# A change to a kernel

A Trainium2 kernel in raw Bass. Each change is traced through the code before it is run; then its result is given, and at the end why.

## The inputs

From the reference program:

~~~python
kernel_name = 'mk_gnn_preln_d2_gnn_r8_4f0a23'
~~~

The reference program's inputs, by name, type and shape:

~~~text
x: float32 [12500, 128]
src: int32 [212500]
dst: int32 [212500]
edge_attr_128: float32 [212500, 128]
L0_gnn_W1: float32 [256, 256]
L0_gnn_b1: float32 [256]
L0_gnn_gamma: float32 [256]
L0_gnn_beta: float32 [256]
L0_gnn_prelu_a: float32 [1]
L0_gnn_W2: float32 [256, 128]
L0_gnn_b2: float32 [128]
~~~

## The kernel

This version passes the check below. Parts that the changes do not touch are left out, as marked.

~~~python
from contextlib import ExitStack
import concourse.bass as bass
from concourse import mybir
F32 = mybir.dt.float32
F32R = mybir.dt.float32r
BF16 = mybir.dt.bfloat16
I32 = mybir.dt.int32
ALU = mybir.AluOpType
ACT = mybir.ActivationFunctionType
AX_X = mybir.AxisListType.X
P = 128
T = 6
R = 3
W = 56
RING = 6
SPLIT = 4
SW = P + 2
NT = 2
POS = 12
STEP_AT = (0, 6)
SUB_DVE = 2
EPS = 1e-5
PAD = -(1 << 20)
def gnn_kernel(nc, x, src, dst, attr, W1, b1, gamma, beta, prelu_a, W2, b2, table, x1_dram, out):
    N, H = x.shape
    E = attr.shape[0]
    F = W1.shape[1]
    assert H == P and F == 2 * P and W1.shape[0] == 2 * P
    GE = T * P
    CE = R * GE
    NC = -(-E // CE)
    NG = -(-E // GE)
    LAST = E - (NC - 1) * CE
    LAST_G = E - (NG - 1) * GE
    LAST_DMAS = (LAST_G >= T) + (LAST_G % T > 0)
    NK = -(-N // (NT * P))
    NTILES = NK * NT
    NPAD = NTILES * P + 64
    TAIL = N - (NTILES - 1) * P
    SE, SREST = E // P, E % P
    assert NC <= P and POS % RING == 0 and POS % SPLIT == 0 and 0 < TAIL <= P and NT == 2
    SAFE = 4
    G_END = NG // POS - 1
    K_END, K_ALL = NK // 2, -(-NK // 2) + 2
    ALL = max(-(-(NG + 6) // POS), K_ALL + 1)
    assert SAFE < G_END <= K_END and K_END > SAFE
    def groups_for(i, s):
        return (i + 1) * POS + 3 * s
    NEED_A = 2 * NT * P * R // POS
    NEED_B = P
    assert all(NEED_A * (g // R) - NEED_B >= NT * P * (k + 1)
               for k in range(NK) for g in range(groups_for(k // 2, k % 2), NG)), "node steps are too early"
    with ExitStack() as ctx:
        def sb(name, shape, dt=F32):
            return ctx.enter_context(nc.sbuf_tensor(name, shape, dt))
        def bank(name):
            return ctx.enter_context(nc.psum_tensor(name, [P, 512], F32))
        def sem(name):
            return ctx.enter_context(nc.semaphore(name))
        acc = sb("acc", [P, NPAD])
        cnt = sb("cnt", [1, NPAD])
# ... lines 62 to 66 left out
        fw = sb("fw", [W, 2, SW])
# ... lines 68 to 75 left out
        ident = sb("ident", [P, P])
# ... lines 77 to 80 left out
        zeros = sb("zeros", [P, NT * P])
# ... lines 82 to 84 left out
        bias = sb("bias", [P, F + P])
# ... lines 86 to 89 left out
        gbn = sb("gbn", [P, 2, 2])
        slope = sb("slope", [P, 2])
        w2n = sb("w2n", [P, 2, P])
        deg_is = sb("deg_is", [P, NTILES])
        stats = sb("stats", [P, 3, NT, 6])
        mv = sb("mv", [P, 3, NT, 2])
        sd = sb("sd", [P, 3, NT])
        rstd = sb("rstd", [P, 3, NT])
        nb = sb("nb", [P, 3, NT])
        cnt1 = sb("cnt1", [P, NT])
        cnt_any = sb("cnt_any", [P, NT])
        inv_cnt = sb("inv_cnt", [P, NT])
        cnt_sd = sb("cnt_sd", [P, NT])
        inv_sd = sb("inv_sd", [P, NT])
        cnt_row = sb("cnt_row", [1, NT * P])
        hTc = sb("hTc", [P, NT * P + NT])
        x1 = sb("x1", [P, 2, NT, P])
        h2 = sb("h2", [P, 2, NT, P])
# ... lines 108 to 113 left out
        def part(at, a, b):
            return work[:, at * P:at * P + a * b].rearrange("p (a b) -> p a b", a=a)
        xa = [part(NT * u, NT, P) for u in range(2)]
        xb = [part(4 + NT * u, NT, P) for u in range(2)]
        agg = [part(8 + NT * u, NT, P) for u in range(2)]
        hb = part(12, NT, P)
        pre = part(14, NT, F)
        mid = part(18, NT, F)
        midn = part(22, NT, F)
        pos = part(26, 2 * NT, P)
        neg = part(30, 2 * NT, P)
        p_sum = [bank(f"p_sum{i}") for i in range(2)]
        p_win = bank("p_win")
        p_hT = bank("p_hT")
        p_pre = bank("p_pre")
        p_agg = bank("p_agg")
        p_mT = bank("p_mT")
        p_out = bank("p_out")
        s_fill = sem("raw_filled")
        s_raw = sem("raw_in")
        s_first = sem("first_row_in")
# ... lines 135 to 149 left out
        s_win = [sem(f"window{l}_ready") for l in range(2)]
        s_add = [sem(f"window{l}_added") for l in range(2)]
# ... lines 152 to 160 left out
        s_gr = [sem(f"general{l}_rows_in") for l in range(2)]
        s_gt = [sem(f"general{l}_turned") for l in range(2)]
        s_ga = [sem(f"general{l}_added") for l in range(2)]
        STEP_SEMS = ("agg clear stat0 var sd rstd0 nb h hTp hT pre prec any cnt midc stat1 midv msd rstd1 midn mT pn "
                     "out x1c stat2 x1v x1sd rstd2 scale2 x1nb h2").split()
        def step_sems(tag):
            S = {name: sem(f"{tag}_{name}") for name in STEP_SEMS}
            for name in ("xa_in", "xb_in", "x1_stored", "h2_stored"):
                S[name] = [sem(f"{tag}_{name}{u}") for u in range(2)]
            return S
        def result_sems(tag):
            S = {name: sem(f"{tag}_{name}") for name in ("moved", "turned", "added")}
            for name in ("x1_in", "stored"):
                S[name] = [sem(f"{tag}_{name}{u}") for u in range(2)]
            return S
        block = ctx.enter_context(nc.Block())
        def wait(eng, s, value):
            if not isinstance(value, int) or value > 0:
                eng.wait_ge(s, value)
        def turns(eng, turn, safe, end, total):
            for i in range(safe):
                turn(i)
            with eng.Fori(safe, end) as i:
                turn(i)
            for i in range(end, total):
                turn(i)
        def run(eng, group_ops, step_ops, S):
            late = POS if group_ops else 0
            def turn(i):
                for p in range(POS):
                    for lag, f in sorted(group_ops, key=lambda o: -o[0]):
                        gi, gp = i + (p - lag) // POS, (p - lag) % POS
                        if not isinstance(gi, int) or 0 <= gi * POS + gp < NG:
                            f(gi, gp)
                    for lag, f in sorted(step_ops, key=lambda o: -o[0]):
                        for s in range(2):
                            back, rest = divmod(p - STEP_AT[s] - lag - late, POS)
                            ki = i + back
                            if rest == 0 and (not isinstance(ki, int) or 0 <= 2 * ki + s < NK):
                                f(S, ki, s)
            if min([lag for lag, f in group_ops + step_ops]) < 0:
                turn(-1)
            if group_ops:
                turns(eng, turn, SAFE, G_END, ALL)
            else:
                turns(eng, turn, SAFE, K_END, K_ALL)
        def slot_steps(u):
            return (NK - u + 1) // 2
        def pass_over(eng, S):
            eng.wait_ge(S["h2"], NK)
            eng.wait_ge(S["clear"], NK)
            for u in range(2):
                eng.wait_ge(S["x1_stored"][u], 16 * slot_steps(u))
                eng.wait_ge(S["h2_stored"][u], 16 * slot_steps(u))
        def result_over(eng, S):
            for u in range(2):
                eng.wait_ge(S["stored"][u], 16 * (slot_steps(u) + (NT - 1 if u == (NK - 1) % 2 else 0)))
        def general(eng):
            eng.wait_ge(s_flag, 1)
            return eng.value_load(flag[0:1, 0:1], min_val=0, max_val=1)
        def node_rows(dram, k):
            return dram[bass.ds(k * (NT * P), NT * P)].rearrange("(j p) h -> p j h", p=P)
# ... lines 223 to 227 left out
        def _(sp):
# ... lines 229 to 255 left out
            def load_x(into, landed, freed):
                def f(S, i, s):
                    k = 2 * i + s
                    if isinstance(k, int) and k == 0:
                        sp.wait_ge(s_source, 1)
                    wait(sp, S[freed], k - 1)
                    if isinstance(k, int) and k == NK - 1:
                        for j in range(NT):
                            n, m = (k * NT + j) * P, P if j < NT - 1 else TAIL
                            sp.dma_start(into[s][0:m, j], x[n:n + m]).then_inc(S[landed][s], 16)
                    else:
                        sp.dma_start(into[s], node_rows(x, k)).then_inc(S[landed][s], 16)
                return f
            def store_nodes(S, i, s):
                k = 2 * i + s
                sp.wait_ge(S["h2"], k + 1)
                sp.dma_start(node_rows(table, k), h2[:, s]).then_inc(S["h2_stored"][s], 16)
                sp.dma_start(node_rows(x1_dram, k), x1[:, s]).then_inc(S["x1_stored"][s], 16)
            step_ops = [(0, load_x(xa, "xa_in", "h")), (12, load_x(xb, "xb_in", "x1c")), (22, store_nodes)]
            run(sp, [(-4, load_rows)], step_ops, S1)
            def slow_tiles(layer):
                def slow_tile(t, n):
                    sp.wait_ge(s_ga[layer], t + 1)
                    sp.dma_start(slow_dst[0:1, 0:n], dst[bass.ds(t * P, n)].rearrange("(a e) -> a e", a=1)).then_inc(s_gd[layer], 16)
                    if layer == 0:
                        sp.dma_start(rows[0:n, 0, 0, :], attr[bass.ds(t * P, n)]).then_inc(s_gr[0], 16)
                    else:
                        sp.dma_start(slow_src[0:n, :], src[bass.ds(t * P, n)].rearrange("(e a) -> e a", a=1)).then_inc(s_gi, 16)
                with sp.Fori(0, SE) as t:
                    slow_tile(t, P)
                if SREST:
                    slow_tile(SE, SREST)
# ... lines 288 to 293 left out
            def load_x1(S, i, s):
                k = 2 * i + s
                wait(sp, S["added"], k - 1)
                sp.dma_start(xb[s], node_rows(x1_dram, k)).then_inc(S["x1_in"][s], 16)
# ... lines 298 to 314 left out
        def _(pool):
            pool.memset(ident[:], 0.0).then_inc(s_ident, 1)
            pool.wait_ge(s_ident, 1)
            pool.affine_select(out=ident[:], in_=ident[:], compare_op=ALU.not_equal, fill=1.0, base=0,
                               pattern=[[-1, P]], channel_multiplier=1).then_inc(s_ident, 1)
            pool.iota(need_i[:], pattern=[[0, R]], base=-NEED_B, channel_multiplier=NEED_A)
            pool.iota(iota_i[:], pattern=[[1, W]], base=0, channel_multiplier=0).then_inc(s_iota, 1)
            pool.memset(zeros[:], 0.0)
            pool.memset(acc[:], 0.0).then_inc(s_acc0, 1)
            def lower(i, p):
                g = i * POS + p
                pool.wait_ge(s_hi, g + 1)
                pool.tensor_tensor(split[:, p % SPLIT, 1, SUB_DVE:T, 0:P], rows[:, p % RING, SUB_DVE:T],
                                   split[:, p % SPLIT, 0, SUB_DVE:T, 0:P].bitcast(F32), ALU.subtract).then_inc(s_lo_p, 1)
            def move_agg(S, i, s):
                k = 2 * i + s
                if S is S1:
                    n = groups_for(i, s)
                    pool.wait_ge(s_add[0], 2 * (min(n, NG) if isinstance(n, int) else n))
                wait(pool, S["pre"], k - 1)
                wait(pool, S["hTp"], k)
                nodes = acc[:, bass.ds(k * (NT * P), NT * P)]
                pool.tensor_copy(agg[s].rearrange("p j h -> p (j h)"), nodes)
                pool.tensor_copy(cnt_row[:], cnt[0:1, bass.ds(k * (NT * P), NT * P)]).then_inc(S["agg"], 1)
                pool.wait_ge(S["agg"], k + 1)
                pool.nop(nofuse=True)
                pool.tensor_copy(nodes, zeros[:]).then_inc(S["clear"], 1)
            step_ops = [(6, move_agg)]
            run(pool, [(1, lower)], step_ops, S1)
            with pool.If(general(pool) > 0):
                pass_over(pool, S1)
                pool.wait_ge(s_final[0], 1)
                run(pool, [], step_ops, S2)
                pass_over(pool, S2)
            pass_over(pool, S1)
            def gather(i, p):
                g, slot = i * POS + p, p % RING
                pool.wait_ge(s_index, g + 1)
                wait(pool, s_win[1], g - RING + 1)
                pool.nop(nofuse=True)
                for t in range(T):
                    pool.indirect_dma_start(rows[:, slot, t], None, table,
                                            bass.IndirectOffsetOnAxis(ap=index[:, slot, t:t + 1], axis=0)).then_inc(s_rows[1][slot], 16)
            run(pool, [(0, gather)], [], None)
            with pool.If(general(pool) > 0):
                def slow_tile(t, n):
                    pool.wait_ge(s_gi, 16 * t + 16)
                    pool.nop(nofuse=True)
                    pool.indirect_dma_start(rows[0:n, 0, 0, :], None, table,
                                            bass.IndirectOffsetOnAxis(ap=slow_src[0:n, 0:1], axis=0)).then_inc(s_gr[1], 16)
                with pool.Fori(0, SE) as t:
                    slow_tile(t, P)
                if SREST:
                    slow_tile(SE, SREST)
        @block.scalar
        def _(act):
# ... lines 371 to 378 left out
            def upper(i, p):
                g = i * POS + p
                act.wait_ge(s_rows[0][p % RING], (i * (POS // RING) + p // RING) * 16 + (16 * LAST_DMAS if isinstance(g, int) and g == NG - 1 else 16))
                wait(act, s_sum, g - SPLIT + 1)
                act.copy(split[:, p % SPLIT, 0, :, 0:P], rows[:, p % RING]).then_inc(s_hi, 1)
            def copy_sums(i, p):
                g = i * POS + p
                act.wait_ge(s_sum, g + 1)
                wait(act, s_win[0], g - 1)
                act.copy(fw[:, p % 2], p_sum[p % 2][0:W, 0:SW]).then_inc(s_fw, 1)
            def x_sd(S, i, s):
                k = 2 * i + s
                act.wait_ge(S["var"], k + 1)
                wait(act, S["rstd0"], k)
                act.activation(sd[:, 0], mv[:, 0, :, 1], ACT.Sqrt, bias=eps[:, 0:1]).then_inc(S["sd"], 1)
            def norm_x(S, i, s):
                k = 2 * i + s
                act.wait_ge(S["nb"], k + 1)
                wait(act, S["hTp"], k)
                for j in range(NT):
                    last = act.activation(hb[:, j], xa[s][:, j], ACT.Relu, scale=rstd[:, 0, j:j + 1], bias=nb[:, 0, j:j + 1])
                last.then_inc(S["h"], 1)
            def copy_hT(S, i, s):
                k = 2 * i + s
                act.wait_ge(S["hTp"], k + 1)
                wait(act, S["pre"], k)
                wait(act, S["any"], k)
                act.copy(hTc[:], p_hT[:, 0:NT * P + NT]).then_inc(S["hT"], 1)
            def copy_pre(S, i, s):
                k = 2 * i + s
                act.wait_ge(S["pre"], k + 1)
                wait(act, S["midc"], k)
                act.copy(pre, p_pre[:, :].rearrange("p (j f) -> p j f", j=NT)).then_inc(S["prec"], 1)
            def mid_sd(S, i, s):
                k = 2 * i + s
                act.wait_ge(S["midv"], k + 1)
                wait(act, S["midn"], k)
                act.activation(cnt_sd[:], cnt1[:], ACT.Sqrt)
                act.activation(sd[:, 1], mv[:, 1, :, 1], ACT.Sqrt, bias=eps[:, 0:1]).then_inc(S["msd"], 1)
            def relus(S, i, s):
                k = 2 * i + s
                act.wait_ge(S["mT"], k + 1)
                wait(act, S["out"], k)
                for a in range(2):
                    t = p_mT[:, a * NT * P:(a + 1) * NT * P].rearrange("p (j h) -> p j h", j=NT)
                    act.activation(pos[:, a * NT:(a + 1) * NT], t, ACT.Relu, scale=gb[:, 0, a:a + 1], bias=gb[:, 1, a:a + 1])
                    last = act.activation(neg[:, a * NT:(a + 1) * NT], t, ACT.Relu, scale=gbn[:, 0, a:a + 1], bias=gbn[:, 1, a:a + 1])
                last.then_inc(S["pn"], 1)
            def x1_sd(S, i, s):
                k = 2 * i + s
                act.wait_ge(S["x1v"], k + 1)
                wait(act, S["rstd2"], k)
                act.activation(sd[:, 2], mv[:, 2, :, 1], ACT.Sqrt, bias=eps[:, 0:1]).then_inc(S["x1sd"], 1)
            def norm_x1(S, i, s):
                k = 2 * i + s
                act.wait_ge(S["x1nb"], k + 1)
                wait(act, S["h2_stored"][s], i * 16)
                for j in range(NT):
                    last = act.activation(h2[:, s, j], x1[:, s, j], ACT.Relu, scale=rstd[:, 2, j:j + 1], bias=nb[:, 2, j:j + 1])
                last.then_inc(S["h2"], 1)
            step_ops = [(4, x_sd), (6, norm_x), (8, copy_hT), (10, copy_pre), (12, mid_sd), (15, relus), (19, x1_sd), (21, norm_x1)]
            act.wait_ge(s_ones, 1)
            act.wait_ge(s_gbn, 1)
            run(act, [(0, upper), (3, copy_sums)], step_ops, S1)
# ... lines 443 to 448 left out
            def copy_index(i, p):
                slot = p % RING
                wait(act, s_rows[1][slot], (i * (POS // RING) + p // RING) * (16 * T))
                act.copy(index[:, slot], source[:, bass.ds(i * POS + p, 1), :].rearrange("p g t -> p (g t)")).then_inc(s_index, 1)
            def move_sums(S, i, s):
                k = 2 * i + s
                if S is R1:
                    n = groups_for(i, s)
                    act.wait_ge(s_add[1], min(n, NG) if isinstance(n, int) else n)
                wait(act, S["turned"], k - 1)
                act.copy(agg[s].rearrange("p j h -> p (j h)"), acc[:, bass.ds(k * (NT * P), NT * P)]).then_inc(S["moved"], 1)
# ... lines 460 to 462 left out
                run(act, [], [(3, move_sums)], R2)
        @block.tensor
        def _(pe):
            banks = [p_hT, p_pre, p_agg, p_mT, p_out]
            def turn_raw():
                for rt in range(R * T):
                    r, t = rt // T, rt % T
                    v = rawf[0:NC, r * GE:(r + 1) * GE].rearrange("c (p t) -> c t p", t=T)[:, t, :]
                    last = pe.transpose(banks[rt // 4][:, (rt % 4) * P:(rt % 4) * P + NC], v, ident[0:NC, 0:NC])
                last.then_inc(s_turned, 1)
# ... lines 473 to 495 left out
            def turn_window(i, p):
                g = i * POS + p
                pe.wait_ge(s_fw, g + 1)
                wait(pe, s_add[0], 2 * g)
                pe.nop(nofuse=True)
                pe.transpose(p_win[:, 0:W], fw[:, p % 2, 0:P], ident[0:W, 0:W])
                pe.transpose(p_win[0:2, 64:64 + W], fw[:, p % 2, P:SW], ident[0:W, 0:W]).then_inc(s_win[0], 1)
            def turn_h(S, i, s):
                k = 2 * i + s
                pe.wait_ge(S["h"], k + 1)
                pe.wait_ge(S["agg"], k + 1)
                wait(pe, S["hT"], k)
                for j in range(NT):
                    pe.transpose(p_hT[:, j * P:(j + 1) * P], hb[:, j], ident[:])
                for j in range(NT):
                    last = pe.matmul(p_hT[:, NT * P + j:NT * P + j + 1], cnt_row[0:1, j * P:(j + 1) * P], ones[0:1, 0:1], start=True, stop=True)
                last.then_inc(S["hTp"], 1)
            def linear1(S, i, s):
                k = 2 * i + s
                pe.wait_ge(S["hT"], k + 1)
                wait(pe, S["prec"], k)
                wait(pe, S["midc"], k)
                for j in range(NT):
                    o = p_pre[:, j * F:(j + 1) * F]
                    pe.matmul(o, ones_b[:, :], bias_parts[:, 0:F], start=True, stop=False)
                    pe.matmul(o, hTc[:, j * P:(j + 1) * P], w1[:, 0], start=False, stop=True)
                    last = pe.matmul(p_agg[:, j * F:(j + 1) * F], agg[s][:, j], w1[:, 1], start=True, stop=True)
                last.then_inc(S["pre"], 1)
            def turn_mid(S, i, s):
                k = 2 * i + s
                pe.wait_ge(S["midn"], k + 1)
                wait(pe, S["pn"], k)
                for a in range(2):
                    for j in range(NT):
                        last = pe.transpose(p_mT[:, (a * NT + j) * P:(a * NT + j + 1) * P], midn[:, j, a * P:(a + 1) * P], ident[:])
                last.then_inc(S["mT"], 1)
            def linear2(S, i, s):
                k = 2 * i + s
                pe.wait_ge(S["pn"], k + 1)
                wait(pe, S["x1c"], k)
                for j in range(NT):
                    o = p_out[:, j * P:(j + 1) * P]
                    pe.matmul(o, ones_b[:, :], bias_parts[:, F:F + P], start=True, stop=False)
                    for a in range(2):
                        pe.matmul(o, pos[:, a * NT + j], w2[:, a], start=False, stop=False)
                        last = pe.matmul(o, neg[:, a * NT + j], w2n[:, a], start=False, stop=(a == 1))
                last.then_inc(S["out"], 1)
            step_ops = [(7, turn_h), (9, linear1), (14, turn_mid), (17, linear2)]
            def general_sums(layer):
                def slow_tile(t, n):
                    pe.wait_ge(s_gr[layer], 16 * t + 16)
                    pe.wait_ge(s_ga[layer], t + 1)
                    pe.transpose(p_win[:, 0:n], rows[0:n, 0, 0, :], ident[0:n, 0:n]).then_inc(s_gt[layer], 1)
                with pe.Fori(0, SE) as t:
                    slow_tile(t, P)
                if SREST:
                    slow_tile(SE, SREST)
# ... lines 553 to 568 left out
            def turn_sums(S, i, s):
                k = 2 * i + s
                pe.wait_ge(S["moved"], k + 1)
                wait(pe, S["added"], k - 1)
                for j in range(NT):
                    last = pe.transpose((p_hT, p_mT)[s][:, j * P:(j + 1) * P], agg[s][:, j], ident[:])
                last.then_inc(S["turned"], 1)
# ... lines 576 to 580 left out
        def _(dve):
            links = [0]
            def link(ins):
                links[0] += 1
                ins.then_inc(s_chain, 1)
                dve.wait_ge(s_chain, links[0])
# ... lines 587 to 607 left out
            link(dve.scalar_tensor_tensor(out=inside, in0=rawf, scalar=float(W), in1=inside, op0=ALU.is_lt, op1=ALU.mult))
            dve.tensor_reduce(good[:], inside, AX_X, ALU.add).then_inc(s_good, 1)
            def take_turned(into):
                v = into[:].rearrange("p (c r) t -> p c (r t)", r=R)
                for b, bank_ in enumerate((p_hT, p_pre, p_agg, p_mT, p_out)):
                    n = min(4, R * T - 4 * b)
                    last = dve.tensor_copy(v[:, :, 4 * b:4 * b + n].rearrange("p c t -> p t c"),
                                           bank_[:, :].rearrange("p (t c) -> p t c", c=P)[:, 0:n, 0:NC])
                return last
# ... lines 617 to 643 left out
            def one_hot(layer):
                used = s_sum if layer == 0 else s_win[1]
                def f(i, p):
                    g = i * POS + p
                    wait(dve, used, g - SPLIT + 1)
                    dve.tensor_tensor(hot[:, p % SPLIT], local[:, bass.ds(g, 1), :].rearrange("p g t -> p (g t)").to_broadcast([P, T, W]),
                                      iota[:].rearrange("p (a w) -> p a w", a=1).to_broadcast([P, T, W]), ALU.is_equal).then_inc(s_hot[layer], 1)
                return f
            def lower(i, p):
                g = i * POS + p
                dve.wait_ge(s_hi, g + 1)
                dve.tensor_tensor(split[:, p % SPLIT, 1, 0:SUB_DVE, 0:P], rows[:, p % RING, 0:SUB_DVE],
                                  split[:, p % SPLIT, 0, 0:SUB_DVE, 0:P].bitcast(F32), ALU.subtract).then_inc(s_lo_d, 1)
            def add_window(layer):
                adds = 2 if layer == 0 else 1
                def f(i, p):
                    g = i * POS + p
                    node = dve.value_load(first_row[0:1, bass.ds(g, 1)], min_val=0, max_val=N - 1)
                    dve.wait_ge(s_win[layer], g + 1)
                    wait(dve, s_add[layer], g * adds)
                    place = acc[:, bass.ds(node, W)]
                    window = p_win if layer == 0 else p_sum[p % 2]
                    dve.tensor_tensor(place, window[:, 0:W], place, ALU.add).then_inc(s_add[layer], 1)
                    if layer == 0:
                        place = cnt[0:1, bass.ds(node, W)]
                        dve.tensor_tensor(place, p_win[0:1, 64:64 + W], place, ALU.add).then_inc(s_add[0], 1)
                return f
            def general_sums(layer):
                dve.memset(acc[:], 0.0)
                if layer == 0:
                    dve.memset(cnt[:], 0.0)
                dve.drain().then_inc(s_ga[layer], 1)
                def slow_tile(t, n):
                    dve.wait_ge(s_gd[layer], 16 * t + 16)
                    dve.wait_ge(s_gt[layer], t + 1)
                    dve.nop(nofuse=True)
                    with dve.Fori(0, n) as e:
                        node = dve.value_load(slow_dst[0:1, bass.ds(e, 1)], min_val=0, max_val=N - 1)
                        place = acc[:, bass.ds(node, 1)]
                        dve.tensor_tensor(place, p_win[:, bass.ds(e, 1)], place, ALU.add)
                        if layer == 0:
                            one = cnt[0:1, bass.ds(node, 1)]
                            dve.tensor_scalar(one, one, 1.0, None, ALU.add)
                        dve.drain()
                    dve.drain().then_inc(s_ga[layer], 1)
                with dve.Fori(0, SE) as t:
                    slow_tile(t, P)
                if SREST:
                    slow_tile(SE, SREST)
                dve.sem_inc(s_final[layer], 1)
            def norm_stats(S, k, which, tiles, stat, done):
                for j in range(NT):
                    last = dve.bn_stats(stats[:, which, j], tiles[j])
                last.then_inc(S[stat], 1)
                dve.wait_ge(S[stat], k + 1)
                dve.nop(nofuse=True)
                for j in range(NT):
                    last = dve.bn_aggr(mv[:, which, j], stats[:, which, j])
                last.then_inc(S[done], 1)
            def x_stats(S, i, s):
                k = 2 * i + s
                dve.wait_ge(S["xa_in"][s], i * 16 + (16 * NT if isinstance(k, int) and k == NK - 1 else 16))
                wait(dve, S["sd"], k)
                wait(dve, S["nb"], k)
                norm_stats(S, k, 0, [xa[s][:, j] for j in range(NT)], "stat0", "var")
            def x_scale(S, i, s):
                k = 2 * i + s
                dve.wait_ge(S["sd"], k + 1)
                wait(dve, S["h"], k)
                dve.reciprocal(rstd[:, 0], sd[:, 0]).then_inc(S["rstd0"], 1)
                dve.wait_ge(S["rstd0"], k + 1)
                dve.scalar_tensor_tensor(out=nb[:, 0], in0=mv[:, 0, :, 0], scalar=-1.0, in1=rstd[:, 0], op0=ALU.mult, op1=ALU.mult).then_inc(S["nb"], 1)
            def mid_stats(S, i, s):
                k = 2 * i + s
                dve.wait_ge(S["hT"], k + 1)
                wait(dve, S["msd"], k)
                wait(dve, S["midn"], k)
                dve.tensor_scalar(cnt_any[:], hTc[:, NT * P:NT * P + NT], 1.0, None, ALU.min)
                dve.tensor_scalar(cnt1[:], hTc[:, NT * P:NT * P + NT], 1.0, None, ALU.max).then_inc(S["any"], 1)
                dve.wait_ge(S["any"], k + 1)
                dve.reciprocal(inv_cnt[:], cnt1[:]).then_inc(S["cnt"], 1)
                dve.wait_ge(S["cnt"], k + 1)
                dve.wait_ge(S["prec"], k + 1)
                for j in range(NT):
                    last = dve.scalar_tensor_tensor(out=mid[:, j], in0=p_agg[:, j * F:(j + 1) * F], scalar=inv_cnt[:, j:j + 1],
                                                    in1=pre[:, j], op0=ALU.mult, op1=ALU.add)
                last.then_inc(S["midc"], 1)
                dve.wait_ge(S["midc"], k + 1)
                norm_stats(S, k, 1, [mid[:, j] for j in range(NT)], "stat1", "midv")
            def mid_norm(S, i, s):
                k = 2 * i + s
                dve.wait_ge(S["msd"], k + 1)
                dve.reciprocal(inv_sd[:], cnt_sd[:])
                dve.reciprocal(rstd[:, 1], sd[:, 1]).then_inc(S["rstd1"], 1)
                dve.wait_ge(S["rstd1"], k + 1)
                wait(dve, S["mT"], k)
                dve.tensor_tensor(deg_is[:, bass.ds(k * NT, NT)], inv_sd[:], cnt_any[:], ALU.mult)
                for j in range(NT):
                    last = dve.tensor_scalar(midn[:, j], mid[:, j], mv[:, 1, j, 0:1], rstd[:, 1, j:j + 1], ALU.subtract, ALU.mult)
                last.then_inc(S["midn"], 1)
            def x1_stats(S, i, s):
                k = 2 * i + s
                dve.wait_ge(S["out"], k + 1)
                dve.wait_ge(S["xb_in"][s], i * 16 + (16 * NT if isinstance(k, int) and k == NK - 1 else 16))
                wait(dve, S["x1_stored"][s], i * 16)
                wait(dve, S["h2"], k - 1)
                dve.tensor_tensor(x1[:, s], p_out[:, 0:NT * P].rearrange("p (j h) -> p j h", j=NT), xb[s], ALU.add).then_inc(S["x1c"], 1)
                dve.wait_ge(S["x1c"], k + 1)
                wait(dve, S["x1sd"], k)
                wait(dve, S["x1nb"], k)
                norm_stats(S, k, 2, [x1[:, s, j] for j in range(NT)], "stat2", "x1v")
            def x1_scale(S, i, s):
                k = 2 * i + s
                dve.wait_ge(S["x1sd"], k + 1)
                dve.wait_ge(S["midn"], k + 1)
                wait(dve, S["h2"], k)
                dve.reciprocal(rstd[:, 2], sd[:, 2]).then_inc(S["rstd2"], 1)
                dve.wait_ge(S["rstd2"], k + 1)
                dve.tensor_tensor(rstd[:, 2], rstd[:, 2], deg_is[:, bass.ds(k * NT, NT)], ALU.mult).then_inc(S["scale2"], 1)
                dve.wait_ge(S["scale2"], k + 1)
                dve.scalar_tensor_tensor(out=nb[:, 2], in0=mv[:, 2, :, 0], scalar=-1.0, in1=rstd[:, 2], op0=ALU.mult, op1=ALU.mult).then_inc(S["x1nb"], 1)
            step_ops = [(3, x_stats), (5, x_scale), (11, mid_stats), (13, mid_norm), (18, x1_stats), (20, x1_scale)]
            dve.wait_ge(s_first, 32)
            dve.wait_ge(s_acc0, 1)
            run(dve, [(0, one_hot(0)), (1, lower), (5, add_window(0))], step_ops, S1)
# ... lines 769 to 790 left out
_INS = ['x', 'src', 'dst', 'edge_attr_128', 'L0_gnn_W1', 'L0_gnn_b1', 'L0_gnn_gamma', 'L0_gnn_beta', 'L0_gnn_prelu_a', 'L0_gnn_W2', 'L0_gnn_b2']
def kernel(**inputs):
# ... lines 793 to 798 left out
    for name in _INS:
        a = _np.ascontiguousarray(inputs[name])
        arrays[f"in_{name}_dram"] = a
        args.append(nc.dram_tensor(f"in_{name}_dram", a.shape, _mybir.dt.from_np(a.dtype), kind="ExternalInput").ap())
    n, h = inputs['x'].shape
    padded = -(-n // (NT * P)) * NT * P
    args.append(nc.dram_tensor("table", (padded, h), F32, kind="Internal").ap())
    args.append(nc.dram_tensor("x1_dram", (padded, h), F32, kind="Internal").ap())
    args.append(nc.dram_tensor("out_0_dram", (n, h), F32, kind="ExternalOutput").ap())
# ... lines 808 to 811 left out
~~~

## The check

Each version is built for the chip and then run in the instruction-level simulator with its race detector on. The run must end, and the outputs must be finite and agree with the reference within bounds. A version can fail by a data race, a semaphore race, a deadlock, NaN or inf, wrong values, a read of memory that it has not written, or a refusal by the build. The simulator fills memory that was never written with NaN and refuses most reads of bytes that still belong to an earlier tile.

## Change 1, to the kernel above

~~~diff
--- before.py
+++ after.py
@@ -19,6 +19,8 @@
 POS = 12
 STEP_AT = (0, 6)
 SUB_DVE = 2
+LAG_TURN_H, LAG_LINEAR2 = 9, 29
+SHARE = (LAG_LINEAR2 - LAG_TURN_H) // (POS // 2)
 EPS = 1e-5
 PAD = -(1 << 20)
 def gnn_kernel(nc, x, src, dst, attr, W1, b1, gamma, beta, prelu_a, W2, b2, table, x1_dram, out):
@@ -39,9 +41,9 @@
     TAIL = N - (NTILES - 1) * P
     SE, SREST = E // P, E % P
     assert NC <= P and POS % RING == 0 and POS % SPLIT == 0 and 0 < TAIL <= P and NT == 2
-    SAFE = 4
+    SAFE = 5
     G_END = NG // POS - 1
-    K_END, K_ALL = NK // 2, -(-NK // 2) + 2
+    K_END, K_ALL = NK // 2, -(-NK // 2) + 4
     ALL = max(-(-(NG + 6) // POS), K_ALL + 1)
     assert SAFE < G_END <= K_END and K_END > SAFE
     def groups_for(i, s):
@@ -95,9 +97,10 @@
         mv = sb("mv", [P, 3, NT, 2])
         sd = sb("sd", [P, 3, NT])
         rstd = sb("rstd", [P, 3, NT])
+        scale2 = sb("scale2", [P, NT])
         nb = sb("nb", [P, 3, NT])
         cnt1 = sb("cnt1", [P, NT])
-        cnt_any = sb("cnt_any", [P, NT])
+        cnt_any = sb("cnt_any", [P, 2, NT])
         inv_cnt = sb("inv_cnt", [P, NT])
         cnt_sd = sb("cnt_sd", [P, NT])
         inv_sd = sb("inv_sd", [P, NT])
@@ -123,12 +126,13 @@
         pos = part(26, 2 * NT, P)
         neg = part(30, 2 * NT, P)
         p_sum = [bank(f"p_sum{i}") for i in range(2)]
-        p_win = bank("p_win")
+        p_wins = [bank(f"p_win{i}") for i in range(2)]
+        p_win = p_wins[0]
         p_hT = bank("p_hT")
         p_pre = bank("p_pre")
         p_agg = bank("p_agg")
         p_mT = bank("p_mT")
-        p_out = bank("p_out")
+        p_out = p_hT[:, 0:NT * P]
         s_fill = sem("raw_filled")
         s_raw = sem("raw_in")
         s_first = sem("first_row_in")
@@ -161,7 +165,7 @@
         s_gr = [sem(f"general{l}_rows_in") for l in range(2)]
         s_gt = [sem(f"general{l}_turned") for l in range(2)]
         s_ga = [sem(f"general{l}_added") for l in range(2)]
-        STEP_SEMS = ("agg clear stat0 var sd rstd0 nb h hTp hT pre prec any cnt midc stat1 midv msd rstd1 midn mT pn "
+        STEP_SEMS = ("agg cntr clear stat0 var sd rstd0 nb h hTp hT pre prec any some csd cnt midc stat1 midv msd rstd1 midn mT pn "
                      "out x1c stat2 x1v x1sd rstd2 scale2 x1nb h2").split()
         def step_sems(tag):
             S = {name: sem(f"{tag}_{name}") for name in STEP_SEMS}
@@ -271,7 +275,7 @@
                 sp.wait_ge(S["h2"], k + 1)
                 sp.dma_start(node_rows(table, k), h2[:, s]).then_inc(S["h2_stored"][s], 16)
                 sp.dma_start(node_rows(x1_dram, k), x1[:, s]).then_inc(S["x1_stored"][s], 16)
-            step_ops = [(0, load_x(xa, "xa_in", "h")), (12, load_x(xb, "xb_in", "x1c")), (22, store_nodes)]
+            step_ops = [(0, load_x(xa, "xa_in", "h")), (26, load_x(xb, "xb_in", "x1c")), (39, store_nodes)]
             run(sp, [(-4, load_rows)], step_ops, S1)
             def slow_tiles(layer):
                 def slow_tile(t, n):
@@ -332,14 +336,20 @@
                     n = groups_for(i, s)
                     pool.wait_ge(s_add[0], 2 * (min(n, NG) if isinstance(n, int) else n))
                 wait(pool, S["pre"], k - 1)
+                nodes = acc[:, bass.ds(k * (NT * P), NT * P)]
+                pool.nop(nofuse=True)
+                pool.tensor_tensor(agg[s].rearrange("p j h -> p (j h)"), nodes, zeros[:], ALU.add).then_inc(S["agg"], 1)
+            def move_counts(S, i, s):
+                k = 2 * i + s
                 wait(pool, S["hTp"], k)
-                nodes = acc[:, bass.ds(k * (NT * P), NT * P)]
-                pool.tensor_copy(agg[s].rearrange("p j h -> p (j h)"), nodes)
-                pool.tensor_copy(cnt_row[:], cnt[0:1, bass.ds(k * (NT * P), NT * P)]).then_inc(S["agg"], 1)
+                pool.nop(nofuse=True)
+                pool.tensor_tensor(cnt_row[:], cnt[0:1, bass.ds(k * (NT * P), NT * P)], zeros[0:1, :], ALU.add).then_inc(S["cntr"], 1)
+            def clear_acc(S, i, s):
+                k = 2 * i + s
                 pool.wait_ge(S["agg"], k + 1)
                 pool.nop(nofuse=True)
-                pool.tensor_copy(nodes, zeros[:]).then_inc(S["clear"], 1)
-            step_ops = [(6, move_agg)]
+                pool.tensor_tensor(acc[:, bass.ds(k * (NT * P), NT * P)], zeros[:], zeros[:], ALU.add).then_inc(S["clear"], 1)
+            step_ops = [(6, move_agg), (7, move_counts), (8, clear_acc)]
             run(pool, [(1, lower)], step_ops, S1)
             with pool.If(general(pool) > 0):
                 pass_over(pool, S1)
@@ -402,6 +412,7 @@
                 k = 2 * i + s
                 act.wait_ge(S["hTp"], k + 1)
                 wait(act, S["pre"], k)
+                wait(act, S["some"], k)
                 wait(act, S["any"], k)
                 act.copy(hTc[:], p_hT[:, 0:NT * P + NT]).then_inc(S["hT"], 1)
             def copy_pre(S, i, s):
@@ -409,21 +420,23 @@
                 act.wait_ge(S["pre"], k + 1)
                 wait(act, S["midc"], k)
                 act.copy(pre, p_pre[:, :].rearrange("p (j f) -> p j f", j=NT)).then_inc(S["prec"], 1)
+                act.wait_ge(S["any"], k + 1)
+                wait(act, S["rstd1"], k)
+                act.activation(cnt_sd[:], cnt1[:], ACT.Sqrt).then_inc(S["csd"], 1)
             def mid_sd(S, i, s):
                 k = 2 * i + s
                 act.wait_ge(S["midv"], k + 1)
-                wait(act, S["midn"], k)
-                act.activation(cnt_sd[:], cnt1[:], ACT.Sqrt)
+                wait(act, S["rstd1"], k)
                 act.activation(sd[:, 1], mv[:, 1, :, 1], ACT.Sqrt, bias=eps[:, 0:1]).then_inc(S["msd"], 1)
-            def relus(S, i, s):
-                k = 2 * i + s
-                act.wait_ge(S["mT"], k + 1)
-                wait(act, S["out"], k)
-                for a in range(2):
+            def relus(a):
+                def f(S, i, s):
+                    k = 2 * i + s
+                    act.wait_ge(S["mT"], k + 1)
+                    wait(act, S["out"], k)
                     t = p_mT[:, a * NT * P:(a + 1) * NT * P].rearrange("p (j h) -> p j h", j=NT)
                     act.activation(pos[:, a * NT:(a + 1) * NT], t, ACT.Relu, scale=gb[:, 0, a:a + 1], bias=gb[:, 1, a:a + 1])
-                    last = act.activation(neg[:, a * NT:(a + 1) * NT], t, ACT.Relu, scale=gbn[:, 0, a:a + 1], bias=gbn[:, 1, a:a + 1])
-                last.then_inc(S["pn"], 1)
+                    act.activation(neg[:, a * NT:(a + 1) * NT], t, ACT.Relu, scale=gbn[:, 0, a:a + 1], bias=gbn[:, 1, a:a + 1]).then_inc(S["pn"], 1)
+                return f
             def x1_sd(S, i, s):
                 k = 2 * i + s
                 act.wait_ge(S["x1v"], k + 1)
@@ -434,9 +447,9 @@
                 act.wait_ge(S["x1nb"], k + 1)
                 wait(act, S["h2_stored"][s], i * 16)
                 for j in range(NT):
-                    last = act.activation(h2[:, s, j], x1[:, s, j], ACT.Relu, scale=rstd[:, 2, j:j + 1], bias=nb[:, 2, j:j + 1])
+                    last = act.activation(h2[:, s, j], x1[:, s, j], ACT.Relu, scale=scale2[:, j:j + 1], bias=nb[:, 2, j:j + 1])
                 last.then_inc(S["h2"], 1)
-            step_ops = [(4, x_sd), (6, norm_x), (8, copy_hT), (10, copy_pre), (12, mid_sd), (15, relus), (19, x1_sd), (21, norm_x1)]
+            step_ops = [(4, x_sd), (8, norm_x), (10, copy_hT), (15, copy_pre), (19, mid_sd), (23, relus(0)), (24, relus(1)), (34, x1_sd), (38, norm_x1)]
             act.wait_ge(s_ones, 1)
             act.wait_ge(s_gbn, 1)
             run(act, [(0, upper), (3, copy_sums)], step_ops, S1)
@@ -463,7 +476,7 @@
                 run(act, [], [(3, move_sums)], R2)
         @block.tensor
         def _(pe):
-            banks = [p_hT, p_pre, p_agg, p_mT, p_out]
+            banks = [p_hT, p_pre, p_agg, p_mT, p_wins[1]]
             def turn_raw():
                 for rt in range(R * T):
                     r, t = rt // T, rt % T
@@ -496,51 +509,61 @@
             def turn_window(i, p):
                 g = i * POS + p
                 pe.wait_ge(s_fw, g + 1)
-                wait(pe, s_add[0], 2 * g)
+                wait(pe, s_add[0], 2 * (g - 1))
                 pe.nop(nofuse=True)
-                pe.transpose(p_win[:, 0:W], fw[:, p % 2, 0:P], ident[0:W, 0:W])
-                pe.transpose(p_win[0:2, 64:64 + W], fw[:, p % 2, P:SW], ident[0:W, 0:W]).then_inc(s_win[0], 1)
+                pe.transpose(p_wins[p % 2][:, 0:W], fw[:, p % 2, 0:P], ident[0:W, 0:W])
+                pe.transpose(p_wins[p % 2][0:2, 64:64 + W], fw[:, p % 2, P:SW], ident[0:W, 0:W]).then_inc(s_win[0], 1)
             def turn_h(S, i, s):
                 k = 2 * i + s
                 pe.wait_ge(S["h"], k + 1)
-                pe.wait_ge(S["agg"], k + 1)
+                pe.wait_ge(S["cntr"], k + 1)
                 wait(pe, S["hT"], k)
+                wait(pe, S["x1c"], k - SHARE)
                 for j in range(NT):
                     pe.transpose(p_hT[:, j * P:(j + 1) * P], hb[:, j], ident[:])
                 for j in range(NT):
                     last = pe.matmul(p_hT[:, NT * P + j:NT * P + j + 1], cnt_row[0:1, j * P:(j + 1) * P], ones[0:1, 0:1], start=True, stop=True)
                 last.then_inc(S["hTp"], 1)
-            def linear1(S, i, s):
-                k = 2 * i + s
-                pe.wait_ge(S["hT"], k + 1)
-                wait(pe, S["prec"], k)
-                wait(pe, S["midc"], k)
-                for j in range(NT):
+            def linear1(j):
+                def f(S, i, s):
+                    k = 2 * i + s
+                    if j == 0:
+                        pe.wait_ge(S["hT"], k + 1)
+                        pe.wait_ge(S["agg"], k + 1)
+                        wait(pe, S["prec"], k)
+                        wait(pe, S["midc"], k)
                     o = p_pre[:, j * F:(j + 1) * F]
                     pe.matmul(o, ones_b[:, :], bias_parts[:, 0:F], start=True, stop=False)
                     pe.matmul(o, hTc[:, j * P:(j + 1) * P], w1[:, 0], start=False, stop=True)
                     last = pe.matmul(p_agg[:, j * F:(j + 1) * F], agg[s][:, j], w1[:, 1], start=True, stop=True)
-                last.then_inc(S["pre"], 1)
+                    if j == NT - 1:
+                        last.then_inc(S["pre"], 1)
+                return f
             def turn_mid(S, i, s):
                 k = 2 * i + s
                 pe.wait_ge(S["midn"], k + 1)
-                wait(pe, S["pn"], k)
+                wait(pe, S["pn"], 2 * k)
                 for a in range(2):
                     for j in range(NT):
                         last = pe.transpose(p_mT[:, (a * NT + j) * P:(a * NT + j + 1) * P], midn[:, j, a * P:(a + 1) * P], ident[:])
                 last.then_inc(S["mT"], 1)
-            def linear2(S, i, s):
-                k = 2 * i + s
-                pe.wait_ge(S["pn"], k + 1)
-                wait(pe, S["x1c"], k)
-                for j in range(NT):
+            def linear2(j):
+                def f(S, i, s):
+                    k = 2 * i + s
+                    if j == 0:
+                        pe.wait_ge(S["pn"], 2 * k + 2)
+                        wait(pe, S["x1c"], k)
+                        n = k + SHARE + 1
+                        pe.wait_ge(S["hT"], min(n, NK) if isinstance(n, int) else n)
                     o = p_out[:, j * P:(j + 1) * P]
                     pe.matmul(o, ones_b[:, :], bias_parts[:, F:F + P], start=True, stop=False)
                     for a in range(2):
                         pe.matmul(o, pos[:, a * NT + j], w2[:, a], start=False, stop=False)
                         last = pe.matmul(o, neg[:, a * NT + j], w2n[:, a], start=False, stop=(a == 1))
-                last.then_inc(S["out"], 1)
-            step_ops = [(7, turn_h), (9, linear1), (14, turn_mid), (17, linear2)]
+                    if j == NT - 1:
+                        last.then_inc(S["out"], 1)
+                return f
+            step_ops = [(LAG_TURN_H, turn_h), (12, linear1(0)), (13, linear1(1)), (22, turn_mid), (LAG_LINEAR2, linear2(0)), (LAG_LINEAR2 + 1, linear2(1))]
             def general_sums(layer):
                 def slow_tile(t, n):
                     pe.wait_ge(s_gr[layer], 16 * t + 16)
@@ -609,7 +632,7 @@
             dve.tensor_reduce(good[:], inside, AX_X, ALU.add).then_inc(s_good, 1)
             def take_turned(into):
                 v = into[:].rearrange("p (c r) t -> p c (r t)", r=R)
-                for b, bank_ in enumerate((p_hT, p_pre, p_agg, p_mT, p_out)):
+                for b, bank_ in enumerate((p_hT, p_pre, p_agg, p_mT, p_wins[1])):
                     n = min(4, R * T - 4 * b)
                     last = dve.tensor_copy(v[:, :, 4 * b:4 * b + n].rearrange("p c t -> p t c"),
                                            bank_[:, :].rearrange("p (t c) -> p t c", c=P)[:, 0:n, 0:NC])
@@ -662,11 +685,11 @@
                     dve.wait_ge(s_win[layer], g + 1)
                     wait(dve, s_add[layer], g * adds)
                     place = acc[:, bass.ds(node, W)]
-                    window = p_win if layer == 0 else p_sum[p % 2]
+                    window = (p_wins if layer == 0 else p_sum)[p % 2]
                     dve.tensor_tensor(place, window[:, 0:W], place, ALU.add).then_inc(s_add[layer], 1)
                     if layer == 0:
                         place = cnt[0:1, bass.ds(node, W)]
-                        dve.tensor_tensor(place, p_win[0:1, 64:64 + W], place, ALU.add).then_inc(s_add[0], 1)
+                        dve.tensor_tensor(place, window[0:1, 64:64 + W], place, ALU.add).then_inc(s_add[0], 1)
                 return f
             def general_sums(layer):
                 dve.memset(acc[:], 0.0)
@@ -691,78 +714,110 @@
                 if SREST:
                     slow_tile(SE, SREST)
                 dve.sem_inc(s_final[layer], 1)
-            def norm_stats(S, k, which, tiles, stat, done):
-                for j in range(NT):
-                    last = dve.bn_stats(stats[:, which, j], tiles[j])
-                last.then_inc(S[stat], 1)
-                dve.wait_ge(S[stat], k + 1)
-                dve.nop(nofuse=True)
-                for j in range(NT):
-                    last = dve.bn_aggr(mv[:, which, j], stats[:, which, j])
-                last.then_inc(S[done], 1)
+            def aggregate(which, stat, done, *read):
+                def f(S, i, s):
+                    k = 2 * i + s
+                    dve.wait_ge(S[stat], k + 1)
+                    for r in read:
+                        wait(dve, S[r], k)
+                    dve.nop(nofuse=True)
+                    for j in range(NT):
+                        last = dve.bn_aggr(mv[:, which, j], stats[:, which, j])
+                    last.then_inc(S[done], 1)
+                return f
             def x_stats(S, i, s):
                 k = 2 * i + s
                 dve.wait_ge(S["xa_in"][s], i * 16 + (16 * NT if isinstance(k, int) and k == NK - 1 else 16))
-                wait(dve, S["sd"], k)
-                wait(dve, S["nb"], k)
-                norm_stats(S, k, 0, [xa[s][:, j] for j in range(NT)], "stat0", "var")
+                wait(dve, S["var"], k)
+                for j in range(NT):
+                    last = dve.bn_stats(stats[:, 0, j], xa[s][:, j])
+                last.then_inc(S["stat0"], 1)
             def x_scale(S, i, s):
                 k = 2 * i + s
                 dve.wait_ge(S["sd"], k + 1)
                 wait(dve, S["h"], k)
                 dve.reciprocal(rstd[:, 0], sd[:, 0]).then_inc(S["rstd0"], 1)
+            def x_shift(S, i, s):
+                k = 2 * i + s
                 dve.wait_ge(S["rstd0"], k + 1)
                 dve.scalar_tensor_tensor(out=nb[:, 0], in0=mv[:, 0, :, 0], scalar=-1.0, in1=rstd[:, 0], op0=ALU.mult, op1=ALU.mult).then_inc(S["nb"], 1)
-            def mid_stats(S, i, s):
+            def count_max(S, i, s):
                 k = 2 * i + s
                 dve.wait_ge(S["hT"], k + 1)
-                wait(dve, S["msd"], k)
-                wait(dve, S["midn"], k)
-                dve.tensor_scalar(cnt_any[:], hTc[:, NT * P:NT * P + NT], 1.0, None, ALU.min)
+                wait(dve, S["csd"], k)
+                wait(dve, S["midn"], k - 1)
+                dve.tensor_scalar(cnt_any[:, s], hTc[:, NT * P:NT * P + NT], 1.0, None, ALU.min).then_inc(S["some"], 1)
                 dve.tensor_scalar(cnt1[:], hTc[:, NT * P:NT * P + NT], 1.0, None, ALU.max).then_inc(S["any"], 1)
+            def count_inv(S, i, s):
+                k = 2 * i + s
                 dve.wait_ge(S["any"], k + 1)
+                wait(dve, S["midc"], k)
                 dve.reciprocal(inv_cnt[:], cnt1[:]).then_inc(S["cnt"], 1)
+            def mid_sum(S, i, s):
+                k = 2 * i + s
                 dve.wait_ge(S["cnt"], k + 1)
                 dve.wait_ge(S["prec"], k + 1)
+                wait(dve, S["midn"], k)
                 for j in range(NT):
                     last = dve.scalar_tensor_tensor(out=mid[:, j], in0=p_agg[:, j * F:(j + 1) * F], scalar=inv_cnt[:, j:j + 1],
                                                     in1=pre[:, j], op0=ALU.mult, op1=ALU.add)
                 last.then_inc(S["midc"], 1)
+            def mid_stats(S, i, s):
+                k = 2 * i + s
                 dve.wait_ge(S["midc"], k + 1)
-                norm_stats(S, k, 1, [mid[:, j] for j in range(NT)], "stat1", "midv")
-            def mid_norm(S, i, s):
-                k = 2 * i + s
+                wait(dve, S["midv"], k)
+                for j in range(NT):
+                    last = dve.bn_stats(stats[:, 1, j], mid[:, j])
+                last.then_inc(S["stat1"], 1)
+            def mid_scale(S, i, s):
+                k = 2 * i + s
+                dve.wait_ge(S["csd"], k + 1)
                 dve.wait_ge(S["msd"], k + 1)
+                wait(dve, S["midn"], k)
                 dve.reciprocal(inv_sd[:], cnt_sd[:])
                 dve.reciprocal(rstd[:, 1], sd[:, 1]).then_inc(S["rstd1"], 1)
+            def mid_norm(S, i, s):
+                k = 2 * i + s
                 dve.wait_ge(S["rstd1"], k + 1)
+                dve.wait_ge(S["some"], k + 1)
                 wait(dve, S["mT"], k)
-                dve.tensor_tensor(deg_is[:, bass.ds(k * NT, NT)], inv_sd[:], cnt_any[:], ALU.mult)
+                dve.tensor_tensor(deg_is[:, bass.ds(k * NT, NT)], inv_sd[:], cnt_any[:, s], ALU.mult)
                 for j in range(NT):
                     last = dve.tensor_scalar(midn[:, j], mid[:, j], mv[:, 1, j, 0:1], rstd[:, 1, j:j + 1], ALU.subtract, ALU.mult)
                 last.then_inc(S["midn"], 1)
-            def x1_stats(S, i, s):
+            def x1_sum(S, i, s):
                 k = 2 * i + s
                 dve.wait_ge(S["out"], k + 1)
                 dve.wait_ge(S["xb_in"][s], i * 16 + (16 * NT if isinstance(k, int) and k == NK - 1 else 16))
                 wait(dve, S["x1_stored"][s], i * 16)
                 wait(dve, S["h2"], k - 1)
-                dve.tensor_tensor(x1[:, s], p_out[:, 0:NT * P].rearrange("p (j h) -> p j h", j=NT), xb[s], ALU.add).then_inc(S["x1c"], 1)
+                dve.tensor_tensor(x1[:, s], p_out.rearrange("p (j h) -> p j h", j=NT), xb[s], ALU.add).then_inc(S["x1c"], 1)
+            def x1_stats(S, i, s):
+                k = 2 * i + s
                 dve.wait_ge(S["x1c"], k + 1)
-                wait(dve, S["x1sd"], k)
-                wait(dve, S["x1nb"], k)
-                norm_stats(S, k, 2, [x1[:, s, j] for j in range(NT)], "stat2", "x1v")
+                wait(dve, S["x1v"], k)
+                for j in range(NT):
+                    last = dve.bn_stats(stats[:, 2, j], x1[:, s, j])
+                last.then_inc(S["stat2"], 1)
             def x1_scale(S, i, s):
                 k = 2 * i + s
                 dve.wait_ge(S["x1sd"], k + 1)
+                wait(dve, S["scale2"], k)
+                dve.reciprocal(rstd[:, 2], sd[:, 2]).then_inc(S["rstd2"], 1)
+            def h2_scale(S, i, s):
+                k = 2 * i + s
                 dve.wait_ge(S["midn"], k + 1)
+                dve.wait_ge(S["rstd2"], k + 1)
                 wait(dve, S["h2"], k)
-                dve.reciprocal(rstd[:, 2], sd[:, 2]).then_inc(S["rstd2"], 1)
-                dve.wait_ge(S["rstd2"], k + 1)
-                dve.tensor_tensor(rstd[:, 2], rstd[:, 2], deg_is[:, bass.ds(k * NT, NT)], ALU.mult).then_inc(S["scale2"], 1)
+                dve.tensor_tensor(scale2[:], rstd[:, 2], deg_is[:, bass.ds(k * NT, NT)], ALU.mult).then_inc(S["scale2"], 1)
+            def h2_shift(S, i, s):
+                k = 2 * i + s
                 dve.wait_ge(S["scale2"], k + 1)
-                dve.scalar_tensor_tensor(out=nb[:, 2], in0=mv[:, 2, :, 0], scalar=-1.0, in1=rstd[:, 2], op0=ALU.mult, op1=ALU.mult).then_inc(S["x1nb"], 1)
-            step_ops = [(3, x_stats), (5, x_scale), (11, mid_stats), (13, mid_norm), (18, x1_stats), (20, x1_scale)]
+                dve.scalar_tensor_tensor(out=nb[:, 2], in0=mv[:, 2, :, 0], scalar=-1.0, in1=scale2[:], op0=ALU.mult, op1=ALU.mult).then_inc(S["x1nb"], 1)
+            step_ops = [(2, x_stats), (3, aggregate(0, "stat0", "var", "sd", "nb")), (5, x_scale), (6, x_shift),
+                        (12, count_max), (13, count_inv), (16, mid_sum), (17, mid_stats), (18, aggregate(1, "stat1", "midv", "msd", "midn")),
+                        (20, mid_scale), (21, mid_norm),
+                        (31, x1_sum), (32, x1_stats), (33, aggregate(2, "stat2", "x1v", "x1sd", "x1nb")), (35, x1_scale), (36, h2_scale), (37, h2_shift)]
             dve.wait_ge(s_first, 32)
             dve.wait_ge(s_acc0, 1)
             run(dve, [(0, one_hot(0)), (1, lower), (5, add_window(0))], step_ops, S1)
~~~

### Trace

1. Inventory of hunks.
 - Constants: `LAG_TURN_H, LAG_LINEAR2 = 9, 29`, so SHARE = 20 // 6 = 3. SAFE becomes 5 and K_ALL gains 2.
 - SBUF: `scale2` is new and `cnt_any` gets two slots.
 - PSUM: `p_wins` has two banks; `p_out` becomes columns 0:256 of p_hT.
 - Semaphores: cntr, some and csd are added.
 - SP: xb load at lag 26, store at lag 39.
 - Pool: move_agg is split into three `tensor_tensor` ops.
 - ACT: cnt_sd moves into copy_pre, relus splits in two (pn counts by 2), h2 uses scale2.
 - PE: turn_raw's fifth bank, the windows, and turn_h/linear1/linear2 with new waits.
 - DVE: the chains are split into single ops with new lags.

2. Space. Banks: p_sum 2, p_wins 2, p_hT, p_pre, p_agg and p_mT make 8, the number the Trainium skill gives. SBUF grows by 16 bytes per partition. A step set goes from 39 semaphores to 42, over two sets; the visible sets hold 84 + 14.

3. Loop range. Step k sits at 6k + lag (plus 12 in S1). The last is store_nodes at 6(NK-1) + 39 = 6NK + 33. For NK even this is turn NK/2 + 2; for NK odd it is (NK-1)/2 + 3. Both are below ceil(NK/2) + 4, and ALL adds one for the S1 delay. In the dynamic loop at i = 5, lag 39 with s = 1 is at offset 57: p = 9 gives back = -4 and ki = 1, so no negative step. The largest dynamic linear2 in S1 has ki = G_END - 4, so k + 4 <= 2·G_END - 3 <= NK. In S2, k <= 2·K_END - 5 and k + 4 <= NK - 1. Later steps are integers and use `min(n, NK)`.

4. Can p_out and p_hT overwrite each other? PE order: turn_h(k+3) at 6k+27, linear2(k) at 6k+29 and +30, turn_h(k+4) at 6k+33. Linear2(k) waits `hT >= k + SHARE + 1` = k+4, so copy_hT(k+3) has read. Turn_h(k+4) waits `x1c >= (k+4) - 3` = k+1, so x1_sum(k) has read. For k = 0: hT >= 4, then turn_h(4) waits x1c >= 1. At k = 10: hT >= 14, then turn_h(14) waits x1c >= 11. At k = NK-1, hT >= NK. Count columns 256:258 were also copied by then. No ACT or DVE access meets a PE write in this bank.

5. Accumulation bits. Linear2(0) ends its group on columns 0:128 before linear2(1) issues `start=True`. The clear affects bits, not data, per the Trainium skill's PSUM page, and no group is open. Residues mod 6 on PE are 3 (turn_h), 0 and 1 (linear1), 4 (turn_mid), 5 and 0 (linear2), so no turn_h falls between the halves. Linear1's halves in p_pre are likewise closed groups.

6. Do the new tight lags deadlock? Relus(0)(k) at ACT 6k+23 waits `out >= k`, produced by linear2(1)(k-1) at PE 6k+24, a later slot. That op follows linear2(0)(k-1), needing hT >= k+3 from copy_hT(k+2) at ACT 6k+22, already issued. It needs pn >= 2k from relus(1)(k-1) at 6k+18, also earlier, and x1c >= k-1 from DVE 6k+19. Linear2(1) has the greatest lag at its PE position, so it precedes linear1(0). Group work before it on PE needs copy_sums, which in each position comes before the steps. The exact PE group lags lie in left-out lines; a lag of 4 for turn_window, between copy_sums 3 and add_window 5, needs ACT 6k+23's group part, issued before relus. Turn_h(m) at 6m+9 needs x1_sum(m-4) at 6m+7. No cycle appears in the printed lines.

7. Windows. turn_window(g) waits `s_add >= 2(g-1)`, both adds of groups 0..g-2: g=1 waits for nothing, g=2 waits for 2, g=13 for 24. Bank g%2 is thus free, and POS is even, so p%2 equals g%2. DVE reads the other bank meanwhile, and the count add now reads `window`. fw reuse is held by copy_sums' `s_win >= g-1`. Is p_wins[1] still read by take_turned? Group 1's window follows hot, which DVE issues after the setup reads; the surrounding setup handshakes are left out, but the printed chain hot→sum→fw→window stands.

8. Pool. agg[s] is rewritten after pre >= k-1, when linear1(k-2) finished. cnt_row waits hTp >= k; PE reads it after `cntr >= k+1`, while linear1 waits `agg >= k+1`. clear_acc waits agg >= k+1. Each operand is SBUF, legal for GpSimd. zeros is set on Pool ahead of `s_acc0`, same partitions on the same cores, and the s_add wait follows DVE's s_acc0 wait. cnt readiness is covered by move_agg's earlier s_add wait in Pool's stream.

9. Counts. hTc is rewritten after pre, some and any >= k, covering all three readers. cnt1 is rewritten after csd >= k; DVE's reciprocal of it was awaited through cnt in mid_sum(k-1) at 6k+10, before count_max(k) at 6k+12. cnt_any[s] waits midn >= k-1, two steps back. cnt_sd waits rstd1 >= k, whose increment follows the inv_sd reciprocal in DVE's strict FIFO. inv_sd waits midn >= k. copy_pre's `any >= k+1` comes from 6k+12, before 6k+15.

10. Mid path. inv_cnt waits midc; mid waits midn (6k+15 before 6k+16); stats waits midv; mv waits msd and midn; sd waits rstd1; midn waits mT. p_mT waits pn >= 2k, and linear2 waits 2k+2: 2 at k=0, 20 at k=9. pos and neg wait out >= k. Each producer precedes its reader.

11. Tail and head. x1_sum waits xb_in, stored and h2 >= k-1; stats waits x1v; mv waits x1sd and x1nb; rstd[2] waits scale2; scale2 waits h2. h2_shift writes nb[2] after h2_scale's h2 wait on the same stream. Store(k-2) at 6k+27 precedes x1_sum at 6k+31. deg_is is ready by midn >= k+1. On the x path, nb[0] and rstd[0] are guarded by x_scale's h >= k, hb by hTp, and stats by var. xb load at 6k+26 waits x1c >= k-1 from 6k+19.

12. Later users of p_hT: turn_sums waits moved, downstream of the table gather, after pass_over's h2 >= NK, which implies all x1c. S2's turn_h waits cntr, issued after Pool's pass_over(S1).

13. Weighing: no fault was followed to failure. The riskiest new access is linear2 into p_hT, closed by `pe.wait_ge(S["hT"], ...)` and by `wait(pe, S["x1c"], k - SHARE)`. What remains open is only the left-out PE group lags and setup handshakes. The forecast is a pass.

Verdict before the run: it passes the check (chance of passing: 87 in 100).

### Result

The version passed the check.

## Why change 1 passed

A near version failed with a data race:

~~~text
RaceCondition: Single-core race (core 0)
WRITE(hTc) without proper synchronization with prior op READ(hTc) which is DVE instruction #171, but this WRITE is only synchronized with DVE instructions through #157.
Prior Instruction I-10401 : DVE TensorScalarPtr out=[dt.float32@cnt_any_set:[[2, 128], [1, 2]]] in=[dt.float32@hTc_set+256:[[258, 128], [1, 2]], 1] op0=AluOpType.min reverse0=False op1=AluOpType.bypass reverse1=False apply_transpose=False is_tensor_scalar_addr=False is_scalar_tensor_tensor=False is_tensor_tensor_scan=False negate_second_output=False  update:S[n_some]++1
[cut]
~~~

From that version to this one (the hunks that bear on the fault; one other is left out):

~~~diff
--- before.py
+++ after.py
@@ -101,5 +101,5 @@
         nb = sb("nb", [P, 3, NT])
         cnt1 = sb("cnt1", [P, NT])
-        cnt_any = sb("cnt_any", [P, NT])
+        cnt_any = sb("cnt_any", [P, 2, NT])
         inv_cnt = sb("inv_cnt", [P, NT])
         cnt_sd = sb("cnt_sd", [P, NT])
@@ -410,4 +413,5 @@
                 act.wait_ge(S["hTp"], k + 1)
                 wait(act, S["pre"], k)
+                wait(act, S["some"], k)
                 wait(act, S["any"], k)
                 act.copy(hTc[:], p_hT[:, 0:NT * P + NT]).then_inc(S["hT"], 1)
@@ -742,4 +746,6 @@
                 dve.wait_ge(S["hT"], k + 1)
                 wait(dve, S["csd"], k)
+                wait(dve, S["midn"], k - 1)
+                dve.tensor_scalar(cnt_any[:, s], hTc[:, NT * P:NT * P + NT], 1.0, None, ALU.min).then_inc(S["some"], 1)
                 dve.tensor_scalar(cnt1[:], hTc[:, NT * P:NT * P + NT], 1.0, None, ALU.max).then_inc(S["any"], 1)
             def count_inv(S, i, s):
@@ -750,8 +756,7 @@
             def mid_sum(S, i, s):
                 k = 2 * i + s
-                wait(dve, S["midn"], k)
-                dve.tensor_scalar(cnt_any[:], hTc[:, NT * P:NT * P + NT], 1.0, None, ALU.min).then_inc(S["some"], 1)
                 dve.wait_ge(S["cnt"], k + 1)
                 dve.wait_ge(S["prec"], k + 1)
+                wait(dve, S["midn"], k)
                 for j in range(NT):
                     last = dve.scalar_tensor_tensor(out=mid[:, j], in0=p_agg[:, j * F:(j + 1) * F], scalar=inv_cnt[:, j:j + 1],
@@ -777,5 +782,5 @@
                 dve.wait_ge(S["some"], k + 1)
                 wait(dve, S["mT"], k)
-                dve.tensor_tensor(deg_is[:, bass.ds(k * NT, NT)], inv_sd[:], cnt_any[:], ALU.mult)
+                dve.tensor_tensor(deg_is[:, bass.ds(k * NT, NT)], inv_sd[:], cnt_any[:, s], ALU.mult)
                 for j in range(NT):
                     last = dve.tensor_scalar(midn[:, j], mid[:, j], mv[:, 1, j, 0:1], rstd[:, 1, j:j + 1], ALU.subtract, ALU.mult)
~~~

It could most easily have broken at hTc, which has one slot: copy_hT of step k overwrites what count_max of step k-1 (`cnt_any`, `cnt1`) and PE's linear1 read. This version keeps it right with `wait(act, S["some"], k)`, `wait(act, S["any"], k)` and `wait(act, S["pre"], k)`, one for each reader.

In the near version the `cnt_any` read stood in mid_sum, at lag 16, and for the readers of hTc copy_hT waited only through pre and any. mid_sum(k) and copy_hT(k+1) both fall at position 6k+16, and any is raised earlier, at 6k+12. The message names the `min` read of hTc, update `n_some`, as unordered. Its writer is likely copy_hT, the only printed write of hTc; the DVE instruction through #157 is likely an earlier increment that was awaited.

Moving the read into count_max brings it early, but mid_norm(k-1), at 6k+15, then still reads cnt_any after count_max(k) at 6k+12. The two slots and `wait(dve, S["midn"], k - 1)` cover that. A single slot there is not run.

The deciding rule comes from the message: a write needs a wait that reaches every prior reader on another engine. In the kernel before the change, both reads stood in one function just ahead of the any increment.

On a chip. No chip run of this version is shown, and a pass in the simulator leaves that open.

The trace in hindsight. The forecast was right. Step 9 decided it: "hTc is rewritten after pre, some and any >= k, covering all three readers". Step 7 calls the chain hot→sum→fw→window printed when PE's part of it, from hot to sum, is left out. Step 6 rested on a guess, turn_window at lag 4; step 7 left the setup handshakes open, and step 12 rests on second-layer code, between the printed gather and turn_sums, that is partly left out. The pass settles those doubts for the simulator only. Step 9 did not say why cnt_any needs two slots: mid_norm(k-1) at 6k+15 reads after count_max(k) at 6k+12.

To carry over. When a software pipeline moves one read of a single-slot buffer to a later stage, list every reader again and check that the next writer waits on a semaphore raised at or after each of those reads.
